# A change to a kernel

A Trainium2 kernel in raw Bass. Each change is traced through the code before it is run; then its result is given, and at the end why.

## The inputs

From the reference program:

~~~python
kernel_name = 'mk_gnn_ffn_d4_gnn_r32_2f7deb'
~~~

The reference program's inputs, by name, type and shape:

~~~text
x: float32 [625, 256]
src: int32 [10000]
dst: int32 [10000]
edge_type_2: int32 [10000]
L0_gnn_W_l: float32 [256, 256]
L0_gnn_W_r: float32 [256, 256]
L0_gnn_b_r: float32 [256]
L0_ffn_ln1_w: float32 [256]
L0_ffn_ln2_w: float32 [256]
L0_ffn_wq: float32 [256, 256]
L0_ffn_wk: float32 [128, 256]
L0_ffn_wv: float32 [128, 256]
L0_ffn_wo: float32 [256, 256]
L0_ffn_router_w: float32 [8, 256]
L0_ffn_w1: float32 [8, 682, 256]
L0_ffn_w2: float32 [8, 256, 682]
L0_ffn_w3: float32 [8, 682, 256]
L1_gnn_W_rel: float32 [2, 256, 256]
L1_gnn_b_rel: float32 [2, 256]
L1_gnn_W_ih: float32 [1024, 256]
L1_gnn_b_ih: float32 [1024]
L1_gnn_b_hh: float32 [1024]
L1_gnn_W1: float32 [128, 256]
L1_gnn_b1: float32 [128]
L1_gnn_W2: float32 [128, 128]
L1_gnn_b2: float32 [128]
L1_gnn_W3: float32 [256, 128]
L1_gnn_b3: float32 [256]
L1_ffn_gamma: float32 [256]
L1_ffn_beta: float32 [256]
L1_ffn_Wr: float32 [256, 8]
L1_ffn_br: float32 [8]
L1_ffn_W1: float32 [8, 256, 512]
L1_ffn_b1: float32 [8, 512]
L1_ffn_W2: float32 [8, 512, 256]
L1_ffn_b2: float32 [8, 256]
L2_gnn_W_u: float32 [8, 256]
L2_gnn_b_u: float32 [8]
L2_gnn_W_v: float32 [8, 256]
L2_ffn_router_w: float32 [8, 256]
L2_ffn_w1: float32 [8, 256, 256]
L2_ffn_b1: float32 [8, 256]
L2_ffn_w2: float32 [8, 256, 256]
L2_ffn_b2: float32 [8, 256]
L3_gnn_dWl1: float32 [3, 256, 256]
L3_gnn_dWr1: float32 [3, 256, 256]
L3_gnn_db1: float32 [3, 256]
L3_gnn_dWl2: float32 [3, 256, 256]
L3_gnn_dWr2: float32 [3, 256, 256]
L3_gnn_db2: float32 [3, 256]
L3_gnn_pool_w: float32 [3, 256]
L3_gnn_uWl1: float32 [2, 256, 256]
L3_gnn_uWr1: float32 [2, 256, 256]
L3_gnn_ub1: float32 [2, 256]
L3_gnn_uWl2: float32 [2, 256, 256]
L3_gnn_uWr2: float32 [2, 256, 256]
L3_gnn_ub2: float32 [2, 256]
L3_ffn_W1: float32 [256, 1024]
L3_ffn_b1: float32 [1024]
L3_ffn_Wg: float32 [1024, 8]
L3_ffn_bg: float32 [8]
L3_ffn_Wd: float32 [8, 1024, 256]
L3_ffn_bd: float32 [8, 256]
~~~

## The kernel

This version passes the check below. Parts that the changes do not touch are left out, as marked.

~~~python
from contextlib import ExitStack
import numpy as np
import concourse.bass as bass
from concourse import mybir
F32 = mybir.dt.float32
BF16 = mybir.dt.bfloat16
F16 = mybir.dt.float16
I32 = mybir.dt.int32
ALU = mybir.AluOpType
ACT = mybir.ActivationFunctionType
AX = mybir.AxisListType
N = 625
D = 256
E = 10000
TP = 125
NT = N // TP
KD = D // 128
NX = 8
HID0 = 682
M0 = -(-HID0 // 128)
FULL0 = HID0 // 128 * 128
REST0 = HID0 - FULL0
SPLIT = 64
TAIL0 = SPLIT + REST0
ET = E // TP
GE = 2
NG = ET // GE
HALVES = ((0, 375), (375, 250))
HALF_TILES = ((0, 3), (3, 5))
LEVELS = (625, 313, 157, 79)
SLOTS = 128
PICKS = {0: 2, 1: 2, 3: 1}
BLOCKS = {L: NX + (k * N - NX) // SLOTS for L, k in PICKS.items()}
MOST = max(BLOCKS.values())
WIDE0 = KD * (2 * FULL0 + TAIL0)
HID1 = 512
M1 = HID1 // 128
# ... lines 38 to 47 stand in the diff
def rounds(L, i):
    b = i % AHEAD[L]
    earlier = sum(len(range(b, BLOCKS[M], AHEAD[M])) for M in PICKS if M < L and b < AHEAD[M])
    return 16 * (earlier + i // AHEAD[L] + 1)
def loads(L, i):
    b = i % BUFFERS[L]
    earlier = sum(len(range(b, BLOCKS[M], BUFFERS[M])) for M in BUFFERS if M < L and b < BUFFERS[M])
    return 16 * (earlier + i // BUFFERS[L] + 1)
NEG = -1.0e30
def tiles(n):
    return [(t, t * TP, min(TP, n - t * TP)) for t in range(-(-n // TP))]
class Fields:
    def __init__(self, *fields):
        self.at, self.size = {}, 0
        for name, width in fields:
            self.at[name] = (self.size, width)
            self.size += width
    def __call__(self, tensor, name, parts=128):
        a, w = self.at[name]
        return tensor[0:parts, a:a + w]
CONST = Fields(("ident", 128), ("ones", 128), ("iota", 626), ("cos", NT * 64), ("sin", NT * 64),
               ("causal", TP), ("before", TP), ("before8", 64), ("groups", 2 * NG), ("cummean", 3 * 313))
ROWS = Fields(("l0_b_r", D), ("l1_b_rel", 2 * D), ("l1_b3", D))
ROWS3 = Fields(*[(f"l3_db{k}_{i}", D) for i in range(3) for k in (1, 2)],
              *[(f"l3_ub{k}_{i}", D) for i in range(2) for k in (1, 2)])
COLS = Fields(("ln1_w", KD), ("ln2_w", KD), ("b_rel", 2 * KD), ("b_ih", 6), ("b_hh", 6), ("g_b1", 1), ("g_b2", 1),
              ("gamma", KD), ("beta", KD), ("l3_b1", 8), ("b_u", 1), ("l1_br", 1), ("l3_bg", 1))
W0 = Fields(("wl", KD * D), ("wr", KD * D), ("wqkv", KD * 512), ("wo", KD * D), ("router", KD * NX))
W1 = Fields(("w_rel", 2 * KD * D), ("w_ih", KD * 768), ("w1", KD * 128), ("w2", 128), ("w3", D))
# ... lines 77 to 80 left out
def build(nc, io, out):
    with ExitStack() as ctx:
        def sb(name, shape, dt=F32):
            return ctx.enter_context(nc.sbuf_tensor(name, shape, dt))
        def sem(name):
            return ctx.enter_context(nc.semaphore(name))
# ... lines 87 to 96 left out
        XN = sb("XN", [TP, NT, D])
# ... lines 98 to 102 left out
        MB = sb("MB", [128, NT * N])
# ... lines 104 to 116 left out
            sem(x) for x in ("patterns_out", "patterns_ready", "groups_in", "tables_in"))
        src_in, dst_in, means_ready, var_taken, root_added, rms_ready = (
            sem(x) for x in ("src_in", "dst_in", "means_ready", "var_taken", "root_added", "rms_ready"))
        power = sb("power", [TP, NT])
        scratch = sb("scratch", [TP, 2 * NT * NX * NX])
        power_set, cell_in, tanh_in, tanh_in_read, tanh_out = (
            sem(x) for x in ("power_set", "cell_in", "tanh_in", "tanh_in_read", "tanh_out"))
        A0T = arena[0:TP, 0:NT * N].rearrange("p (t n) -> p t n", t=NT)
        A1T = arena[0:TP, NT * N:2 * NT * N].rearrange("p (t n) -> p t n", t=NT)
        AR = (A0T, A1T)
        PS = ctx.enter_context(nc.psum_tensor("PS", [128, 8, 512], F32))
        PF = PS[:, :, :].rearrange("p b n -> p (b n)")
        ident = CONST(const, "ident")
        ones = CONST(const, "ones")
        def wv(tensor, fields, name, k):
            return fields(tensor, name).rearrange("p (k n) -> p k n", k=k)
        const_in, w0_in, x_in, type_in, small_in, gnn3_in, w1_3_in = (
            sem(n) for n in ("const_in", "w0_in", "x_in", "type_in", "small_in", "gnn3_in", "w1_3_in"))
        slot_in = [sem(f"slot_in{b}") for b in range(2)]
        out_done = sem("out_done")
        act_full, act_free = sem("act_full"), sem("act_free")
        dve_full, dve_free = sem("dve_full"), sem("dve_free")
        chain = sem("chain")
        onehots, edge_mm = ([sem(f"{x}{d}") for d in range(NT)] for x in ("onehots", "edge_mm"))
        adj_full, adj_copied, adj_copied_act = sem("adj_full"), sem("adj_copied"), sem("adj_copied_act")
        assert GE * NG == ET
        var_ready, rstd_ready = sem("var_ready"), sem("rstd_ready")
        xn_ready = sem("xn_ready")
# ... lines 145 to 150 stand in the diff
        hid_full, hid_free, y_full, y_used = ({L: sem(f"{x}{L}") for L in (2,)}
                                              for x in ("hid_full", "hid_free", "y_full", "y_used"))
        silu_ready = sem("silu_ready")
        bsum_ready, gates_ready, cell_tanh, cell_ready = (
            sem(x) for x in ("bsum_ready", "gates_ready", "cell_tanh", "cell_ready"))
        wuv_ready, u_full, u_out, shift_ready, gat_exp, larger_ready, gat_tr, gat_pt = (
            sem(x) for x in ("wuv_ready", "u_full", "u_out", "shift_ready", "gat_exp", "larger_ready", "gat_tr",
                             "gat_pt"))
        gat_out, gat_sums, gat_turned, gat_y, gat_taken = (
            sem(x) for x in ("gat_out", "gat_sums", "gat_turned", "gat_y", "gat_taken"))
        u_in = [sem(f"u_in{b}") for b in range(2)]
        pattern_ready, numbered = sem("pattern_ready"), sem("numbered")
        chosen_ready, slots_ready, rows_ready, spill_ready, flat_out = (
            sem(x) for x in ("chosen_ready", "slots_ready", "rows_ready", "spill_ready", "flat_out"))
        xs_full, xs_taken, ys_full, ys_taken = ({L: sem(f"{x}{L}") for L in PICKS}
                                                for x in ("xs_full", "xs_taken", "ys_full", "ys_taken"))
        xs_in, ys_out = ([sem(f"{x}{b}") for b in range(max(AHEAD.values()))] for x in ("xs_in", "ys_out"))
        mixed_in = [sem(f"mixed_in{t}") for t in range(NT)]
        pair_full, pair_taken = sem("pair_full"), sem("pair_taken")
        wide_in, narrow_in = ([sem(f"{x}{b}") for b in range(2)] for x in ("wide_in", "narrow_in"))
        expert_in = [sem(f"expert_in{b}") for b in range(max(BUFFERS.values()))]
        left_taken, gnn3_used = sem("left_taken"), sem("gnn3_used")
        act1_full, act1_taken = sem("act1_full"), sem("act1_taken")
        router_in = sem("router_in")
        skip_ready, msg_ready = sem("skip_ready"), sem("msg_ready")
        rows_in, x_biased, skip_biased = sem("rows_in"), sem("x_biased"), sem("skip_biased")
        proj_full, proj_taken, inv_ready, scaled_ready = (
            sem(x) for x in ("proj_full", "proj_taken", "inv_ready", "scaled_ready"))
# ... lines 179 to 216 left out
        vv = view(MB, NT * 384, TP, NT, 128)
# ... lines 218 to 237 left out
        XL = {1: view(MB, 0, TP, 3, D), 2: view(MB, 768, TP, 2, D), 3: view(MB, 1280, TP, 1, D)}
# ... lines 239 to 306 left out
        hidden_turned = {}
# ... lines 308 to 326 left out
        def _(pe):
# ... lines 328 to 333 left out
            def dve_bank():
                if n["v"] >= 4:
                    pe.wait_ge(dve_free, n["v"] - 3)
                n["v"] += 1
                return 4 + (n["v"] - 1) % 4
            def emptied():
                pe.wait_ge(act_free, n["a"])
                pe.wait_ge(dve_free, n["v"])
            def stay_busy(bank, times):
                for _ in range(times):
                    pe.matmul(PS[:, bank, 0:128], ident, ident, start=True, stop=True)
            def transposes(src, rows_=N, wait=True, busy=0):
                ts = tiles(rows_)
                for part in (ts[:4], ts[4:]):
# ... lines 348 to 350 left out
                    if part[0][0] == 0:
                        stay_busy(banks[0], busy)
                    for t, c0, c in part:
# ... lines 354 to 356 left out
                        mm = [pe.transpose(PS[:, banks[k], c0 - part[0][1]:c0 - part[0][1] + c],
                                           src[0:c, t, k * 128:(k + 1) * 128], ident[0:c, 0:c]) for k in range(KD)]
# ... lines 359 to 475 left out
                    base = 3 * (d % 2)
                    def edge_tile(q):
                        for m in range(NT):
                            mm = pe.matmul(PS[0:TP, base + m // 2, m % 2 * 2 * TP:(m % 2 + 1) * 2 * TP],
                                           src_hot[d % 2][:, q, m * TP:(m + 1) * TP], dst_hot[d % 2][:, q, :],
                                           start=False, stop=False)
                        mm.then_inc(edge_mm[d], 1)
                    if d >= 2:
                        pe.wait_ge(adj_copied_act, d - 1)
                    if d == 0:
                        pe.wait_ge(zeros_ready, 1)
                    for b in range(3):
                        pe.matmul(PS[0:TP, base + b, 4 * TP:512], zeros[:, 0:TP], zeros[:, 0:512 - 4 * TP], start=True, stop=False)
                    for q in range(2):
                        pe.wait_ge(onehots[d], q + 1)
                        edge_tile(q)
                    with pe.Fori(0, more, 2) as i:
                        for q in range(4):
                            pe.wait_ge(onehots[d], 2 * i + (q + 3))
                            edge_tile((q + 2) % 4)
                    for b in range(3):
                        mm = pe.matmul(PS[0:TP, base + b, 4 * TP:512], zeros[:, 0:TP], zeros[:, 0:512 - 4 * TP], start=False, stop=True)
                    mm.then_inc(adj_full, 1)
                    if d + 1 < NT:
                        more = further(d + 1)
                    beside(d)
                pe.wait_ge(act_free, n["a"])
            def layer0_attention():
# ... lines 504 to 509 stand in the diff
                        mm = pe.matmul(PS[0:c, bank, :], XT[:, k, c0:c0 + c], wqkv[:, k, :],
                                       start=(k == 0), stop=(k == KD - 1))
# ... lines 512 to 524 stand in the diff
                def scores(s):
                    t, g, j = STEPS[s]
                    keys, at = (t + 1) * TP, score_at_step(s)
                    if s >= 2:
                        pe.wait_ge(probs_ready, needs_room(s) + 1)
                    for c0, c1 in ((0, min(keys, 512)), (512, keys)):
                        if c1 > c0:
                            mm = pe.matmul(PF[0:TP, at + c0:at + c1],
                                           qkT[64 * g:64 * g + 64, j, t * TP:(t + 1) * TP],
                                           qkT[64 * g:64 * g + 64, 2, c0:c1], start=True, stop=True)
                    mm.then_inc(scores_full, 1)
                def turn(s):
                    t, g, j = STEPS[s]
# ... lines 538 to 544 stand in the diff
                        if kb == 4:
                            pe.wait_ge(pt_copied, s)
                        mm = pe.transpose(PS[0:TP, bank, at:at + TP], probs[s % 4][:, kb * TP:(kb + 1) * TP],
                                          ident[0:TP, 0:TP])
                    mm.then_inc(pt_full, 1)
                def output(m):
                    t, g, j = STEPS[2 * m]
                    if m:
                        pe.wait_ge(y_taken, m)
                    if m == pairs - 1:
                        stay_busy(6, 3)
                    pe.wait_ge(pt_copied, 2 * m + 2)
                    for kb in range(t + 1):
                        mm = pe.matmul(PS[0:64, 6, 0:2 * TP], vv[:, kb, 64 * g:64 * g + 64],
                                       pT[m % 2][:, kb, :], start=(kb == 0), stop=(kb == t))
                    mm.then_inc(y_out_full, 1)
                def project(m):
                    t, k_ = STEPS[2 * m][0], LAST.index(m)
                    if k_:
                        pe.wait_ge(proj_taken, k_)
                    if k_ == NT - 1:
                        stay_busy(7, 4)
                    pe.wait_ge(y_taken, m + 1)
                    for k in range(KD):
                        mm = pe.matmul(PS[0:TP, 7, 0:D], XT[:, k, t * TP:(t + 1) * TP], wo[:, k, :],
                                       start=(k == 0), stop=(k == KD - 1))
# ... lines 571 to 585 stand in the diff
                stay_busy(bank, {0: 13, 1: 9, 3: 0}[L])
                pe.wait_ge(pattern_ready, 3)
                pe.wait_ge(chosen_ready, NTH[L] + 1)
                pe.matmul(PS[0:TP, bank, 0:(NT + 1) * NX], upper, chosen.rearrange("p t e -> p (t e)"),
                          start=True, stop=False)
                for t in range(NT):
                    later = NT - t
                    mm = pe.matmul(PS[0:TP, bank, (t + 1) * NX:(NT + 1) * NX].rearrange("p (t e) -> p t e", e=NX), ones16,
                                   chosen[:, t, :].unsqueeze(1).broadcast_to([TP, later, NX]),
                                   start=False, stop=(t == NT - 1))
                mm.then_inc(dve_full, 1)
            def slot_table(L):
                pairs = PICKS[L] * NT
                pe.wait_ge(dve_free, n["v"])
                bank = dve_bank()
                stay_busy(bank, {0: 20, 1: 20, 3: 15}[L])
                pe.wait_ge(slots_ready, NTH[L] + 1)
                for a in range(pairs):
                    mm = pe.matmul(PS[:, bank, 0:2 * BLOCKS[L]], in_slot(L)[:, a, :], values(L)[:, a, :],
                                   start=(a == 0), stop=(a == pairs - 1))
                mm.then_inc(dve_full, 1)
            def turn_rows(L, i):
                depth = AHEAD[L]
                pe.wait_ge(xs_in[i % depth], rounds(L, i))
                if i:
                    pe.wait_ge(xs_taken[L], i)
                for k in range(KD):
                    mm = pe.transpose(PS[:, 7, k * 128:(k + 1) * 128], xs_rows[L][:, i % depth, k * 128:(k + 1) * 128],
                                      ident)
                mm.then_inc(xs_full[L], 1)
            def layer0_moe():
# ... lines 617 to 622 left out
                def up(i):
# ... lines 624 to 630 left out
                    for bank, ms in enumerate(((0, 1), (2, 3), (4,))):
# ... lines 632 to 653 left out
                stay_busy(7, 16)
# ... lines 655 to 663 left out
            def moe(L, blocks, floats1):
                hid = HT[:, 0:blocks * N].rearrange("p (m n) -> p m n", m=blocks)
                per = 2 * blocks
                with pe.Fori(0, NX // 2) as i:
                    for b in range(2):
# ... lines 669 to 671 left out
                        for half, (c0, c) in enumerate(HALVES):
# ... lines 673 to 683 left out
            def feature_major(w, kk, m_blocks, src, m0=0):
                for m in range(m0, m0 + m_blocks):
                    for c0, c in HALVES:
                        bank = act_bank()
                        for k in range(kk):
                            mm = pe.matmul(PS[:, bank, 0:c], w[:, k, m * 128:(m + 1) * 128], src[:, k, c0:c0 + c],
                                           start=(k == 0), stop=(k == kk - 1))
                        mm.then_inc(act_full, 1)
            def layer1_gnn():
# ... lines 693 to 714 left out
                pe.wait_ge(dve_free, n["v"])
                stay_busy(4 + n["v"] % 4, 10)
# ... lines 717 to 727 left out
            def layer1_moe():
# ... lines 729 to 755 left out
                stay_busy(7, 15)
# ... lines 757 to 767 left out
            def layer2_gnn():
# ... lines 769 to 784 left out
                hidden_turned["uv"] = n["a"]
# ... lines 786 to 799 left out
                stay_busy(4, 10)
# ... lines 801 to 847 left out
            def layer3_gnn():
                pe.wait_ge(gnn3_in, 96)
                for i in range(3):
# ... lines 851 to 863 left out
                    pe.wait_ge(dve_free, n["v"])
                    stay_busy(4, (2, 4, 13)[i])
# ... lines 866 to 876 left out
                    for t, c0, c in ts:
                        if t == 0:
                            stay_busy(4, (2, 2, 6)[i])
# ... lines 880 to 908 left out
                src, small = XL[3], LEVELS[3]
                for i in (1, 0):
# ... lines 911 to 921 left out
                    def combine(wl, wr_, other):
                        for t, c0, c in ts:
                            bank = dve_bank()
                            parts = [(other, wr_)] + [(CMT, wl)] * (c0 < small)
                            for j, (src_, w) in enumerate(parts):
# ... lines 927 to 932 left out
                    running_mean(src, small)
# ... lines 934 to 944 left out
                    src, small = XN, rows_
                pe.sem_inc(gnn3_used, 1)
            def layer3_moe():
# ... lines 948 to 955 left out
                def turn_hidden(t):
# ... lines 957 to 962 left out
                    hidden_turned[t] = n["a"]
# ... lines 964 to 990 left out
                stay_busy(0, 32)
# ... lines 992 to 1011 left out
        def _(dve):
            n = {"v": 0, "chain": 0, "norm": 0}
            def link(ins):
                n["chain"] += 1
                ins.then_inc(chain, 1)
                dve.wait_ge(chain, n["chain"])
            def taken(ins):
                ins.then_inc(dve_free, 1)
# ... lines 1020 to 1023 left out
            def own_banks():
                dve.wait_ge(dve_free, n["v"])
# ... lines 1026 to 1032 left out
            def add_and_measure():
                for t in range(NT + 1):
                    if t < NT:
                        b = bank()
                        taken(dve.tensor_tensor(X[:, t, :], X[:, t, :], PS[0:TP, b, 0:D], ALU.add))
                    if t:
                        dve.wait_ge(dve_free, n["v"] - (t < NT))
                        ins = dve.bn_stats(stats[:, t - 1, :], X[:, t - 1, :])
                link(ins)
            def layer_norm(src, dst, signal, measured=False, times=1.0, plus=1e-5):
                mv = col[:, 64:64 + NT * 2].rearrange("p (t s) -> p t s", t=NT)
                if not measured:
                    for t in range(NT):
                        ins = dve.bn_stats(stats[:, t, :], src[:, t, 0:D])
# ... lines 1047 to 1051 left out
                for t in range(NT):
                    ins = dve.tensor_scalar(dst[:, t, 0:D], src[:, t, 0:D], mv[:, t, 0:1], col[:, 8 + t:9 + t],
# ... lines 1054 to 1081 left out
            def take_transposes(dst, rows_=N, scale=None, bias=None):
                ts = tiles(rows_)
                for part in (ts[:4], ts[4:]):
# ... lines 1085 to 1088 left out
                    if scale is None:
                        taken(dve.tensor_copy(dst[:, 0, c0:c1], PS[:, b, 0:c1 - c0]))
                    elif bias is None:
                        taken(dve.tensor_scalar(dst[:, 0, c0:c1], PS[:, b, 0:c1 - c0], scale[:, 0:1], None, ALU.mult))
                    else:
                        taken(dve.tensor_scalar(dst[:, 0, c0:c1], PS[:, b, 0:c1 - c0], scale[:, 0:1], bias[:, 0:1],
                                                ALU.mult, ALU.add))
            def take_projected(rows_):
                for t, c0, c in tiles(rows_):
                    b = bank()
                    taken(dve.tensor_copy(XWE[0:c, t, 0:D], PS[0:c, b, 0:D]))
            def take_root(rows_, bias):
                for t, c0, c in tiles(rows_):
                    b = bank()
                    taken(dve.tensor_tensor(ROOT[0:c, t, :], PS[0:c, b, 0:D], ROWS3(rows3, bias, TP)[0:c, :],
                                            ALU.add))
                own_banks()
            def sage(rows_, level, first, finish):
                ts = tiles(rows_)
                rd = 80 + 8 * level
                for t, c0, c in ts:
# ... lines 1110 to 1115 left out
                    taken(ins)
                    own_banks()
# ... lines 1118 to 1128 left out
            def gating(L):
# ... lines 1130 to 1134 left out
                taken(dve.tensor_copy(lg, PS[0:TP, b, 0:NT * NX].rearrange("p (t e) -> p t e", t=NT)))
                own_banks()
# ... lines 1137 to 1185 left out
            def routing(L):
# ... lines 1187 to 1195 left out
                if L == 1:
                    dve.wait_ge(router_in, 16)
                    taken(dve.tensor_tensor(lg, logit, l1_br.unsqueeze(1).broadcast_to([TP, NT, NX]), ALU.add))
                else:
                    taken(dve.tensor_copy(lg, logit))
                own_banks()
# ... lines 1202 to 1222 left out
                taken(dve.tensor_copy(order, PS[0:TP, b, 0:(NT + 1) * NX].rearrange("p (t e) -> p t e", e=NX)))
                own_banks()
# ... lines 1225 to 1240 left out
                for c, v in enumerate((place, blk)):
# ... lines 1242 to 1262 left out
                taken(dve.tensor_copy(table[:, 0:2 * blocks], PS[:, b, 0:2 * blocks]))
                own_banks()
# ... lines 1265 to 1304 left out
            def edges():
# ... lines 1306 to 1330 left out
                ins.then_inc(dve_free, 7)
                dve.wait_ge(dve_free, 7)
# ... lines 1333 to 1384 left out
                cut = slice((NT - 1) * TP, N)
                dve.tensor_copy(AB[:, :, 2:4, cut], PS[0:TP, 1, 0:4 * TP].rearrange("p (m r c) -> p r m c", m=2, r=2))
                dve.tensor_copy(AB[:, :, 4, cut], PS[0:TP, 2, 0:2 * TP].rearrange("p (r c) -> p r c", r=2)
                                ).then_inc(adj_copied, 1)
                dve.wait_ge(adj_copied, 1)
                both_types(NT - 1)
                finish_taken(NT - 3)
                finish_taken(NT - 2)
                dve.memset(ahead_mask[:, 0:N - TP], 0.0)
                dve.wait_ge(tables_in, 32)
                dve.tensor_copy(ahead_mask[:, N - TP:N], CONST(const, "causal", TP))
                b = bank()
                dve.wait_ge(act_free, 18)
                ins = finish(NT - 1, PS[0:TP, b, 0:D + 1])
                taken(ins)
                own_banks()
            def layer0_attention():
                layer_and_rms_norm()
                take_transposes(XT, scale=COLS(cols, "ln1_w"))
                residual_norm()
                cos = CONST(const, "cos", TP).rearrange("p (t n) -> p t n", t=NT)
                sin = CONST(const, "sin", TP).rearrange("p (t n) -> p t n", t=NT)
                for t in range(NT):
                    b = bank()
                    src = PS[0:TP, b, 0:384].rearrange("p (h n) -> p h n", h=6)
                    r0 = rope[:, 0, :].rearrange("p (h n) -> p h n", h=6)
                    r1 = rope[:, 1, :].rearrange("p (h n) -> p h n", h=6)
                    def per_head(v, n0, n1):
# ... lines 1413 to 1420 stand in the diff
                    b = bank()
                    taken(dve.tensor_copy(qkT[:, :, t * TP:(t + 1) * TP],
                                          PS[:, b, 0:375].rearrange("p (k n) -> p k n", k=3)))
                mx, nmx, rsum, rinv = (col[:, 160 + 4 * k:164 + 4 * k] for k in range(4))
                def row_max(s):
                    t, g, j = STEPS[s]
                    r, keys, at = s % 4, (t + 1) * TP, score_at_step(s)
                    dve.wait_ge(scores_full, s + 1)
                    score = PF[0:TP, at:at + keys]
                    link(dve.tensor_tensor_reduce(score, score, ahead_mask[:, N - keys:N], 1.0, -3.0e38, ALU.add, ALU.max,
                                                  mx[:, r:r + 1]))
                    if s >= 4:
                        dve.wait_ge(probs_ready, s - 3)
                    dve.tensor_scalar(nmx[:, r:r + 1], mx[:, r:r + 1], -0.125, None, ALU.mult).then_inc(nmax_ready, 1)
                def invert(s):
                    r = s % 4
                    dve.wait_ge(probs_ready, s + 1)
                    if s >= 4:
                        dve.wait_ge(scaled_ready, s - 3)
                    dve.reciprocal(rinv[:, r:r + 1], rsum[:, r:r + 1]).then_inc(inv_ready, 1)
                def take_turned(s):
                    t, g, j = STEPS[s]
                    m, near = s // 2, min(t + 1, 4)
                    dve.wait_ge(pt_full, s + 1)
                    if m >= 2:
                        dve.wait_ge(y_out_full, m - 1)
                    ins = dve.tensor_copy(pT[m % 2][:, 0:near, j * TP:(j + 1) * TP], turned(4 + j)[:, 0:near, :])
                    if t == 4:
                        ins = dve.tensor_copy(pT[m % 2][:, 4, j * TP:(j + 1) * TP], PS[0:TP, 7, j * 128:j * 128 + TP])
                    ins.then_inc(pt_copied, 1)
                def take_projected_rows(m):
                    t, k = STEPS[2 * m][0], LAST.index(m)
                    dve.wait_ge(proj_full, k + 1)
                    dve.tensor_tensor(XN[:, t, :], XN[:, t, :], PS[0:TP, 7, 0:D], ALU.add).then_inc(proj_taken, 1)
                    dve.wait_ge(proj_taken, k + 1)
                    dve.tensor_tensor_reduce(ROOT[:, t, :], XN[:, t, :], XN[:, t, :], 1.0, 0.0, ALU.mult,
                                             ALU.add, col[:, 24 + t:25 + t]).then_inc(chain, 1)
                    n["chain"] += 1
# ... lines 1459 to 1465 stand in the diff
                        if k < len(STEPS):
# ... lines 1467 to 1474 stand in the diff
                n["chain"] += 1
                take_transposes(XT, scale=COLS(cols, "ln2_w"))
                dve.memset(chosen[:, NT, :], 0.0)
                for b in range(2):
                    dve.memset(gated[b][:, M0 - 1, :], 0.0)
                routing(0)
                dve.wait_ge(xs_full[0], 1)
                take_rows(0, 0)
                for i in range(BLOCKS[0]):
                    if i >= 2:
                        dve.wait_ge(ys_full[0], i - 1)
                    for bank, ms in enumerate(((0, 1), (2, 3), (4,))):
                        if i == 0 and bank == 2:
                            dve.wait_ge(xs_full[0], 2)
                            take_rows(0, 1)
                        dve.wait_ge(silu_ready, 3 * i + bank + 1)
                        w, m = len(ms) * SLOTS, ms[0]
                        ins = dve.tensor_tensor(gated[i % 2][:, m:m + len(ms), :], swish[:, m:m + len(ms), :],
                                                PS[:, bank, w:2 * w].rearrange("p (m n) -> p m n", n=SLOTS), ALU.mult)
                        if bank == 2:
                            ins = dve.tensor_tensor(gated[i % 2][SPLIT:TAIL0, M0 - 1, :], swish[SPLIT:TAIL0, M0 - 1, :],
                                                    PS[SPLIT:TAIL0, bank, 2 * w:2 * w + SLOTS], ALU.mult)
                        ins.then_inc(pair_taken, 1)
                    if 0 < i < BLOCKS[0] - 1:
                        dve.wait_ge(xs_full[0], i + 2)
                        dve.wait_ge(pair_full, 3 * i)
                        take_rows(0, i + 1)
                mix_rows(0)
            def layer1_gnn():
# ... lines 1504 to 1507 left out
                for r in range(2):
                    for t in range(NT):
                        b = bank()
                        taken(dve.tensor_tensor(msg[r][:, t, 0:D], PS[0:TP, b, 0:D],
                                                ROWS(rows, "l1_b_rel", TP)[:, r * D:(r + 1) * D], ALU.add))
                        own_banks()
# ... lines 1514 to 1523 left out
            def layer1_moe():
# ... lines 1525 to 1542 left out
                for t in range(NT):
                    b = bank()
                    taken(dve.tensor_tensor(X[:, t, :], X[:, t, :], PS[0:TP, b, 0:D], ALU.add))
                own_banks()
                mix_rows(1)
            def layer2_gnn():
# ... lines 1549 to 1603 left out
                taken(dve.tensor_copy(vcol, PS[0:TP, b, 0:NT * 40].rearrange("p (t e) -> p t e", t=NT)[:, :, 32:40]))
                own_banks()
# ... lines 1606 to 1661 left out
            def layer3_gnn():
# ... lines 1663 to 1710 left out
                for i in (1, 0):
                    ts = tiles(LEVELS[i])
                    for t, c0, c in ts:
                        skip = SKIP[i][0:c, t, :]
                        if c0 < LEVELS[3 if i else 1]:
                            b = bank()
                            taken(dve.tensor_tensor(skip, PS[0:c, b, 0:D], skip, ALU.add))
                            own_banks()
                        dve.tensor_scalar(ROOT[0:c, t, :], skip, 0.0, None, ALU.max).then_inc(xn_ready, 1)
                    take_transposes(ST, LEVELS[i])
                    if i:
                        for t, c0, c in ts:
                            b = bank()
                            taken(dve.tensor_tensor(XN[0:c, t, :], PS[0:c, b, 0:D],
# ... lines 1725 to 1729 left out
            def layer3_moe():
# ... lines 1731 to 1747 left out
                for t in range(NT):
                    b = bank()
                    taken(dve.tensor_tensor(X[:, t, :], X[:, t, :], PS[0:TP, b, 0:D], ALU.add))
                own_banks()
# ... lines 1752 to 1765 left out
        def _(act):
# ... lines 1767 to 1783 left out
            def take_projected(rows_):
                for t, c0, c in tiles(rows_):
                    b = bank()
                    act.activation(XWE[0:c, t, 0:D], PS[0:c, b, 0:D], ACT.Copy).then_inc(act_free, 1)
# ... lines 1788 to 1800 left out
            def edges():
                total, neg_mean, squares, shift = (col[:, a:a + NT] for a in (24, 32, 40, 48))
                act.wait_ge(patterns_out, 1)
                act.activation(iota16, numbers[:, 0:626], ACT.Copy).then_inc(patterns_ready, 1)
                act.wait_ge(patterns_out, 2)
                act.activation(target16.rearrange("p d c -> p (d c)"), numbers[:, 626:626 + 2 * NT * TP], ACT.Copy
                               ).then_inc(patterns_ready, 1)
                act.wait_ge(x_in, 32)
                for t in range(NT):
                    ins = act.activation(XN[:, t, :], X[:, t, :], ACT.Copy, accum_out=total[:, t:t + 1])
                ins.then_inc(means_ready, 1)
                act.wait_ge(means_ready, 1)
                act.activation(neg_mean, total, ACT.Copy, scale=-1.0 / D).then_inc(means_ready, 1)
# ... lines 1814 to 1822 left out
                def take(dst, src):
                    b = n["a"]
                    n["a"] += 1
                    act.wait_ge(act_full, n["a"])
                    act.activation(dst, PS[0:dst.shape[0], 7 - b % 2, 0:src], ACT.Copy).then_inc(act_free, 1)
                def adjacency(d):
                    cut = slice(d * TP, (d + 1) * TP)
                    base = 3 * (d % 2)
                    act.wait_ge(adj_full, d + 1)
                    for b in range(2 if d < NT - 1 else 1):
                        ins = act.activation(AB[:, :, 2 * b:2 * b + 2, cut],
                                             PS[0:TP, base + b, 0:4 * TP].rearrange("p (m r c) -> p r m c", m=2, r=2),
                                             ACT.Copy)
                    if d < NT - 1:
                        ins = act.activation(AB[:, :, 4, cut], PS[0:TP, base + 2, 0:2 * TP].rearrange("p (r c) -> p r c", r=2),
                                             ACT.Copy)
                    ins.then_inc(adj_copied_act, 1)
                for d in range(NT):
                    adjacency(d)
                    if d == 0:
                        for k in range(KD):
                            take(XT[:, k, 0:4 * TP], 4 * TP)
                        for k in range(KD):
                            take(XT[:, k, 4 * TP:N], TP)
                    if d == 1:
                        for t in range(NT):
                            take(XWE[:, t, 0:D], D)
                    for t in {1: (0, 1), 2: (2, 3, 4)}.get(d, ()):
                        take(ROOT[:, t, :], D)
                    if d:
# ... lines 1853 to 1858 stand in the diff
                    r, keys, at = s % 4, (t + 1) * TP, score_at_step(s)
                    act.wait_ge(nmax_ready, s + 1)
                    if s >= 4:
                        act.wait_ge(pt_full, s - 3)
                    act.activation(probs[r][:, 0:keys], PF[0:TP, at:at + keys], ACT.Exp,
                                   bias=nmx[:, r:r + 1], scale=0.125, accum_out=rsum[:, r:r + 1]).then_inc(probs_ready, 1)
                def normalise(s):
                    t, g, j = STEPS[s]
                    r, keys = s % 4, (t + 1) * TP
                    act.wait_ge(inv_ready, s + 1)
                    act.activation(probs[r][:, 0:keys], probs[r][:, 0:keys], ACT.Identity,
                                   scale=rinv[:, r:r + 1]).then_inc(scaled_ready, 1)
                def take_output(m):
                    t, g, j = STEPS[2 * m]
                    act.wait_ge(y_out_full, m + 1)
                    for j in range(2):
                        ins = act.activation(XT[64 * j:64 * j + 64, g, t * TP:(t + 1) * TP],
                                             PS[0:64, 6, j * TP:(j + 1) * TP], ACT.Copy)
                    ins.then_inc(y_taken, 1)
                weigh(0)
# ... lines 1879 to 1892 stand in the diff
                for i in range(BLOCKS[0] + 1):
                    if i < BLOCKS[0]:
                        for bank, ms in enumerate(((0, 1), (2, 3), (4,))):
                            act.wait_ge(pair_full, 3 * i + bank + 1)
                            w, m = len(ms) * SLOTS, ms[0]
                            if i:
                                act.wait_ge(pair_taken, 3 * (i - 1) + bank + 1)
                            ins = act.activation(swish[:, m:m + len(ms), :],
                                                 PS[:, bank, 0:w].rearrange("p (m n) -> p m n", n=SLOTS), ACT.Silu)
                            if bank == 2:
                                ins = act.activation(swish[SPLIT:TAIL0, M0 - 1, :], PS[0:REST0, bank, 2 * w:2 * w + SLOTS],
                                                     ACT.Silu)
                            ins.then_inc(silu_ready, 1)
                    if i:
                        act.wait_ge(ys_full[0], i)
                        b = (i - 1) % AHEAD[0]
                        if i > AHEAD[0]:
                            act.wait_ge(ys_out[b], rounds(0, i - 1 - AHEAD[0]))
                        act.activation(ys[0][:, b, :], PS[:, 5 + (i - 1) % 2, 0:D],
                                       ACT.Copy).then_inc(ys_taken[0], 1)
            def layer1_gnn():
                take_transposes(XT)
                act.wait_ge(bsum_ready, 1)
                for r in range(2):
                    feature_major(KD, ACT.Relu, lambda m: ST[:, m, :],
                                  lambda m: COLS(cols, "b_rel")[:, r * KD + m:r * KD + m + 1])
                feature_major(KD, ACT.Identity, lambda m: ST[:, m, :], lambda m: 0.0)
                for m in range(6):
# ... lines 1921 to 1931 left out
            def hidden(L, blocks, at):
                hid = HT[:, 0:blocks * N].rearrange("p (m n) -> p m n", m=blocks)
                act.sem_inc(hid_free[L], 4)
                with act.Fori(0, NX // 2) as i:
                    for b in range(2):
                        for half, (c0, c) in enumerate(HALVES):
# ... lines 1938 to 1942 left out
            def turn_comb():
                for c0, c in ((0, 500), (500, 125)):
                    b = bank()
                    act.activation(combT[:, c0:c0 + c], PS[0:NX, b, 0:c], ACT.Copy).then_inc(act_free, 1)
# ... lines 1947 to 1959 left out
            def layer2_gnn():
# ... lines 1961 to 1982 left out
                def take_sums(h, part):
# ... lines 1984 to 1987 left out
                    act.activation(sums_t[:, h % 2, c0:c0 + c], PS[0:33, bank, 0:c], ACT.Copy).then_inc(gat_sums, 1)
                def take_y(h):
                    act.wait_ge(gat_turned, h + 1)
                    act.activation(heads_y[:, h * NT:(h + 1) * NT, :],
                                   PS[0:TP, h % 2, 128:128 + NT * 33].rearrange("p (t c) -> p t c", t=NT),
                                   ACT.Copy).then_inc(gat_y, 1)
# ... lines 1994 to 2009 left out
            def layer3_gnn():
                load_table(ACT.Exp)
                for i in range(3):
# ... lines 2013 to 2026 left out
                    if i < 2:
                        for t, c0, c in tiles(rows_):
                            b = bank()
                            act.activation(SKIP[i][0:c, t, :], PS[0:c, b, 0:D], ACT.Copy).then_inc(act_free, 1)
                            act.wait_ge(act_free, n["a"])
                            act.sem_inc(skip_ready, 1)
                        for t, c0, c in tiles(rows_):
                            b = bank()
                            act.activation(BM[0:c, t, 0:kept], PS[0:c, b, 0:kept], ACT.Copy).then_inc(act_free, 1)
                        for kt, k0, kc in tiles(kept):
                            b = bank()
                            act.activation(ADJ[i + 1][0:kc, kt, :], PS[0:kc, b, 0:kept],
                                           ACT.Copy).then_inc(act_free, 1)
                small = LEVELS[3]
                for i in (1, 0):
                    for which in range(2):
                        for k in range(KD):
                            b = bank()
                            act.activation(CMT[:, k, 0:small], PS[:, b, 0:small], ACT.Copy).then_inc(act_free, 1)
# ... lines 2046 to 2048 left out
            def layer3_moe():
# ... lines 2050 to 2054 left out
                def take_hidden(t):
                    for half in range(2):
                        b = bank()
                        act.activation(hidden_rows[t][:, half * 512:(half + 1) * 512], PS[0:TP, b, :],
                                       ACT.Copy).then_inc(act_free, 1)
# ... lines 2060 to 2062 left out
                for i in range(BLOCKS[3]):
# ... lines 2064 to 2066 left out
                    act.activation(xs[3][i % 2][:, 0:4, :], PS[:, 2 * (i % 2), :].rearrange("p (m n) -> p m n", m=4),
                                   ACT.Copy).then_inc(left_taken, 1)
# ... lines 2069 to 2102 left out
            pool.tensor_tensor(upper, CONST(const, "before", TP), ident[0:TP, 0:TP], ALU.add).then_inc(pattern_ready, 1)
# ... lines 2104 to 2169 left out
        def _(sp):
            def in_rows(dst, src, signal):
                for p0, p1 in ((0, 120), (120, TP)):
                    sp.dma_start(dst[p0:p1], src[p0:p1]).then_inc(signal, 16)
# ... lines 2174 to 2178 left out
            in_rows(nodes[:, 0, :], io["src"], src_in)
# ... lines 2180 to 2200 left out
            def experts(L, size):
# ... lines 2202 to 2207 left out
                sp.wait_ge(act_free, hidden_turned["uv"])
                sp.dma_start(u_rows, uvT[0:NX, :]).then_inc(u_out, 16)
                sp.wait_ge(u_out, 16)
                for b, (h0, h1) in enumerate(((1, 3), (3, NX))):
# ... lines 2212 to 2291 left out
            for t in range(NT):
                sp.wait_ge(act_free, hidden_turned[t])
# ... lines 2294 to 2309 left out
def constants():
# ... lines 2311 to 2324 left out
    put("sin", (np.sin(emb) * sign).reshape(NT, TP, 64).transpose(1, 0, 2))
# ... lines 2326 to 2336 left out
def kernel(**inputs):
# ... lines 2338 to 2359 left out
    for j, name in enumerate(("L2_gnn_b_u", "L1_ffn_br", "L3_ffn_bg")):
        per_expert[0:NX, j] = a[name]
    pre = "L3_gnn_"
    host = {
        "const": constants(),
        **{name: np.ascontiguousarray(a[key].reshape(ET, TP).T)
           for name, key in (("src", "src"), ("dst", "dst"), ("etype", "edge_type_2"))},
# ... lines 2367 to 2398 left out
~~~

## The check

Each version is built for the chip and then run in the instruction-level simulator with its race detector on. The run must end, and the outputs must be finite and agree with the reference within bounds. A version can fail by a data race, a semaphore race, a deadlock, NaN or inf, wrong values, a read of memory that it has not written, or a refusal by the build. The simulator fills memory that was never written with NaN and refuses most reads of bytes that still belong to an earlier tile.

## Change 1, to the kernel above

~~~diff
--- before.py
+++ after.py
@@ -38,10 +38,10 @@
 SIZE1 = KD * HID1 + M1 * D + M1
 M3 = 8
 HID3 = M3 * 128
-STEPS = [(t, g, j) for t in range(NT - 1, -1, -1) for g in range(2) for j in range(2)]
-LAST = [max(s for s, (u, g, j) in enumerate(STEPS) if u == t) // 2 for t in range(NT - 1, -1, -1)]
+STEPS = [(t, g, j) for t, g in ((4, 0), (4, 1), (3, 0), (0, 0), (3, 1), (0, 1), (2, 0), (1, 0), (2, 1), (1, 1)) for j in range(2)]
+LAST = [max(s for s, (u, g, j) in enumerate(STEPS) if u == t) // 2 for t in (4, 3, 0, 2, 1)]
 OPENED = [[s + 2] if s < 2 else [2 * s, 2 * s + 1] if s < 4 else [s + 4] for s in range(len(STEPS) - 4)]
-OPENED += [[] for s in range(7)]
+OPENED += [[] for s in range(9)]
 AHEAD = {0: 4, 1: 4, 3: 4}
 BUFFERS = {1: 7, 3: 9}
 NTH = {L: j for j, L in enumerate(PICKS)}
@@ -145,6 +145,7 @@
         gnn_weights_used = sem("gnn_weights_used")
         layer_done = sem("layer_done")
         zeros_ready, at_ready, rope_ready = sem("zeros_ready"), sem("at_ready"), sem("rope_ready")
+        rotated = sem("rotated")
         scores_full, nmax_ready, probs_ready = sem("scores_full"), sem("nmax_ready"), sem("probs_ready")
         pt_full, pt_copied, y_out_full, y_taken = (sem(x) for x in ("pt_full", "pt_copied", "y_out_full", "y_taken"))
         logit_ready, exp_ready, comb_ready = sem("logit_ready"), sem("exp_ready"), sem("comb_ready")
@@ -504,6 +505,7 @@
                 transposes(ROOT, busy=18)
                 emptied()
                 wqkv = wv(w0, W0, "wqkv", KD)
+                hidden_turned["qkv"] = n["v"]
                 for t, c0, c in tiles(N):
                     bank = dve_bank()
                     for k in range(KD):
@@ -512,13 +514,14 @@
                     mm.then_inc(dve_full, 1)
                 for t, c0, c in tiles(N):
                     bank = dve_bank()
-                    if t == 4:
-                        stay_busy(bank, 5)
+                    if t >= 3:
+                        stay_busy(bank, (9, 9)[t - 3])
                     pe.wait_ge(rope_ready, t + 1)
                     for k in range(3):
                         mm = pe.transpose(PS[:, bank, k * TP:(k + 1) * TP], qk[:, t, k * 128:(k + 1) * 128],
                                           ident[0:TP, 0:TP])
                     mm.then_inc(dve_full, 1)
+                stay_busy(0, 5)
                 emptied()
                 wo = wv(w0, W0, "wo", KD)
                 pairs = len(STEPS) // 2
@@ -538,7 +541,7 @@
                     if s >= 2:
                         pe.wait_ge(pt_copied, s - 1)
                     if s == 0:
-                        stay_busy(4, 12)
+                        stay_busy(4, 10)
                     pe.wait_ge(scaled_ready, s + 1)
                     for kb in range(t + 1):
                         bank, at = (4 + j, kb * 128) if kb < 4 else (7, j * 128)
@@ -571,15 +574,15 @@
                     mm.then_inc(proj_full, 1)
                 scores(0)
                 scores(1)
-                for s in range(len(STEPS) + 2):
+                for s in range(len(STEPS) + 4):
                     for opened in OPENED[s]:
                         scores(opened)
                     if s < len(STEPS):
                         turn(s)
+                    if s % 2 == 0 and s // 2 - 2 in LAST:
+                        project(s // 2 - 2)
                     if s % 2 == 0 and 2 <= s <= 2 * pairs:
                         output(s // 2 - 1)
-                    if s % 2 and (s - 3) // 2 in LAST:
-                        project((s - 3) // 2)
                 pe.wait_ge(proj_taken, NT)
             def places(L):
                 bank = dve_bank()
@@ -1413,8 +1416,8 @@
                         return v[:, t, n0:n1].unsqueeze(1).broadcast_to([TP, 6, n1 - n0])
                     dve.tensor_tensor(r0, src, per_head(cos, 0, 64), ALU.mult)
                     dve.tensor_tensor(r1[:, :, 0:32], src[:, :, 32:64], per_head(sin, 0, 32), ALU.mult)
-                    link(dve.tensor_tensor(r1[:, :, 32:64], src[:, :, 0:32], per_head(sin, 32, 64), ALU.mult))
-                    taken(dve.tensor_copy(vv[:, t, :], PS[0:TP, b, 384:512]))
+                    dve.tensor_tensor(r1[:, :, 32:64], src[:, :, 0:32], per_head(sin, 32, 64), ALU.mult).then_inc(rotated, 1)
+                    dve.wait_ge(rotated, t + 1)
                     link(dve.tensor_tensor(qk[:, t, :], rope[:, 0, :], rope[:, 1, :], ALU.add))
                     dve.sem_inc(rope_ready, 1)
                 for t in range(NT):
@@ -1459,7 +1462,7 @@
                 row_max(0)
                 row_max(1)
                 invert(0)
-                for s in range(len(STEPS) + 3):
+                for s in range(len(STEPS) + 4):
                     for opened in OPENED[s]:
                         row_max(opened)
                     for k in (range(s + 1, s + 2) if s < 3 else range(4, 6) if s == 3 else range(s + 2, s + 3)):
@@ -1467,8 +1470,9 @@
                             invert(k)
                     if s < len(STEPS):
                         take_turned(s)
-                    if s % 2 == 0 and (s - 4) // 2 in LAST:
-                        take_projected_rows((s - 4) // 2)
+                    if s % 2 == 1 and (s - 5) // 2 in LAST[:-1]:
+                        take_projected_rows((s - 5) // 2)
+                take_projected_rows(LAST[-1])
             def layer0_moe():
                 rms_norm()
                 dve.tensor_tensor(X[:, :, :], X[:, :, :], XN[:, :, :], ALU.add).then_inc(chain, 1)
@@ -1853,6 +1857,10 @@
                         take(sums[:, d - 1, :], D + 1)
             def layer0_attention():
                 take_transposes(XT, scale=COLS(cols, "ln1_w"))
+                for t in range(NT):
+                    act.wait_ge(rotated, t + 1)
+                    act.activation(vv[:, t, :], PS[0:TP, 4 + (hidden_turned["qkv"] + t) % 4, 384:512], ACT.Copy
+                                   ).then_inc(dve_free, 1)
                 nmx, rsum, rinv = (col[:, 164 + 4 * k:168 + 4 * k] for k in range(3))
                 def weigh(s):
                     t, g, j = STEPS[s]
@@ -1879,14 +1887,14 @@
                 weigh(1)
                 normalise(0)
                 for s in range(len(STEPS) + 2):
+                    if s % 2 and s >= 3:
+                        take_output((s - 3) // 2)
                     ready = [s + 1] if s < 3 else [4, 5] if s == 3 else [s + 2]
                     for j in range(2):
                         if j < len(OPENED[s]):
                             weigh(OPENED[s][j])
                         if j < len(ready) and ready[j] < len(STEPS):
                             normalise(ready[j])
-                    if s % 2 and s >= 3:
-                        take_output((s - 3) // 2)
             def layer0_moe():
                 take_transposes(XT, scale=COLS(cols, "ln2_w"))
                 gating(0)
~~~

### Trace

1. The hunks, in order.
- `STEPS` is reordered to pairs (4,0),(4,1),(3,0),(0,0),(3,1),(0,1),(2,0),(1,0),(2,1),(1,1). `LAST` follows, and `OPENED` gets nine empty entries.
- A semaphore `rotated` is added.
- PE: `hidden_turned["qkv"] = n["v"]` records the bank count before the qkv loop.
- PE: `stay_busy` is used for t>=3, on bank 0 before `emptied()`, and with 10 trips in `turn`.
- PE: the attention loop runs to len+4, and `project(s // 2 - 2)` comes before `output`.
- DVE: the `vv` copy with its `dve_free` increment goes away. The last product increments `rotated`.
- DVE: the attention loop is longer, `take_projected_rows` runs at odd s, and the last one runs after the loop.
- ACT: five `vv` copies from PSUM, each incrementing `dve_free`.
- ACT: `take_output` moves to the head of the trip.

2. Tables. The ten pairs give 20 steps. The last pair index is 1 for t=4, 4 for t=3, 5 for t=0, 8 for t=2 and 9 for t=1, so `LAST` = [1,4,5,8,9], ascending. `OPENED` has 16+9 = 25 entries. The loops index up to 23 on PE and DVE and 21 on ACT, all inside it. Steps 0 to 3 still have 625 keys and all later ones at most 500, so the two-bank scores remain the first four. `score_at_step` and `needs_room` are left out.

3. Does every project run, with a matching take? PE's `project(m)` runs at s = 2m+4: 6, 12, 14, 20, 22. `output(m)` runs at 2m+2, the last at 20. DVE takes m = 1, 4, 5, 8 at s = 2m+5 = 7, 13, 15, 21, and m = 9 after the loop. The counts are five and five, and `LAST.index(m)` gives k = 0..4 in that order on both sides.

4. Can the new order deadlock?
- At PE s=6, `project(1)` waits `y_taken` 2. That comes from `take_output(1)` at the head of ACT s=5, which needs `y_out_full` 2 from PE's `output(1)` at s=4.
- ACT s=4 needs `weigh(8)` (`row_max(8)` at DVE s=4, `scores(8)` at PE s=4) and `normalise(6)` (`invert(6)` at DVE s=4). Those are all producers no later than s=4.
- At PE s=12, `project(4)` needs `take_output(4)` at ACT s=11, which needs `output(4)` at PE s=10. DVE takes it at s=13, after PE s=12.
- At the end, `project(9)` at s=22 needs `take_output(9)` at ACT s=21, which needs `output(9)` at PE s=20. `output(9)` needs `pt_copied` 20 from DVE s=19.
The printed waits show no cycle; `needs_room` remains unseen.

5. Banks 6 and 7. `turn` writes bank 7 only for t=4, s=0..3. `project(1)` waits `y_taken` 2, which follows `output(1)` and its `pt_copied` 4, so DVE has finished reading bank 7. Later projects wait `proj_taken`. Bank 6 is rewritten only after `pe.wait_ge(y_taken, m)`. The slices of `XT` for a t are both written by pair m, since `y_taken` m+1 covers g=0 and g=1.

6. The new ACT read of PSUM. With B = `hidden_turned["qkv"]`, `dve_bank()` returns 4 + (B+t)%4, the same expression as ACT's. The operand is 125 by 128 fp32, PSUM to SBUF, legal for ScalarE. Does it collide with DVE on that bank? DVE's last read of the bank carries `.then_inc(rotated, 1)`, and ACT waits t+1; DVE then works on the next bank. The Trainium skill's PSUM page makes two engines on one bank and quadrant an error even for two reads, so this wait matters, and it closes the pair. The name `"qkv"` is set while the PE body is traced, before ACT's.

7. `rope` and `vv`. Removing `link` takes the chain wait, but `dve.wait_ge(rotated, t + 1)` stands in front of the add that reads both halves. `vv` is read by PE in `output`, after `emptied()` has waited for the full `dve_free` count B+10, which needs all five ACT increments. `stay_busy(0,5)` writes bank 0 while only banks 4 to 7 are in play, after the earlier `emptied()`.

8. Who increments `dve_free` now? Through the qkv loop it is ACT, once per `vv` copy. In the following loop it is DVE, by `taken(dve.tensor_copy(qkT...` . PE's waits are `pe.wait_ge(dve_free, n["v"] - 3)`. By hand, from B:
- qkv t=4 has n = B+4 and waits B+1: only vv0 can give it.
- Transposes t=0 have n = B+5 and wait B+2: vv0 and vv1, since no qkT copy can exist yet.
- Transposes t=1 have n = B+6 and wait B+3: meant as vv0, vv1, vv2.
- t=2 waits B+4, t=3 waits B+5, t=4 waits B+6.

9. Can a qkT copy fill the count at t=1? DVE copies qkT0 after its five rotations and after `dve_full` for transposes t=0. Transposes t=0 need `rope_ready` 1 and `dve_free` B+2. Neither DVE nor PE has by then waited for vv2, vv3 or vv4: `rotated` goes from DVE to ACT only, and `link` waits on DVE's own `chain`. The body of DVE's `bank()` is left out; its callers pair it with PE's `dve_full`. So the set {vv0, vv1, qkT0} reaches B+3 with vv2 still pending.

10. What would that wait then permit? Transposes t=1 take bank 4+(B+6)%4, the same bank as qkv t=2, whose columns 384:512 vv2 reads. PE would write 0:375 of that bank while ACT reads it, a bank conflict in the sense of the skill's PSUM page. Could ACT's lead exclude it? ACT's copies are likely finished early, as each follows one rotation while DVE has several more operations. That is timing, and the architecture page says engines run in parallel and synchronise only through semaphores. The t=2 and t=3 waits have the same defect with qkT0 and qkT1 against vv3 and vv4.

11. Before the change the same ten increments all came from DVE in one program order, so the count named the copy. Now two engines add to one counter with no order between vv2..vv4 and qkT0, qkT1.

12. Weighing. The attention reorder traces cleanly, apart from the unseen score placement. The fault met first is the `dve_free` wait for transposes t=1, which different increments can meet. It is there on every schedule as a semaphore ambiguity, whereas the actual bank overlap needs a late ACT. The forecast is that the race detector reports a semaphore race; a data race report on banks 4 to 7 is the next possibility.

Verdict before the run: it fails with a semaphore race (chance of passing: 24 in 100).

### Result

The version failed with a semaphore race.

~~~text
SemaphoreRace: DVE (I-5164) increments semaphore 131:dve_free from 15 to 16 and is not ordered after PE (I-582)'s wait for it >= 13, which can be met by Activation (I-7305) (incremented it to 13) and also by this update: on hardware the wait may pass after either.
~~~

## Trying a fix

Step 9 found this fault. With B = 10, PE's wait for 13 is the one before transposes t=1, Activation's 13 is vv2, and DVE's 15 to 16 is the first `qkT` copy, which nothing orders after vv2.

~~~diff
--- before.py
+++ after.py
@@ -1421,4 +1421,5 @@
                     link(dve.tensor_tensor(qk[:, t, :], rope[:, 0, :], rope[:, 1, :], ALU.add))
                     dve.sem_inc(rope_ready, 1)
+                own_banks()
                 for t in range(NT):
                     b = bank()
~~~

`own_banks()` makes DVE wait for B+5, hence for all five `vv` copies, before any `qkT` increment. Every PE wait from B+1 to B+5 then has one meaning. The copies need only `rotated`, so no cycle arises. The count rests on the partly unseen `bank()`. The unseen score placement under the reordered `STEPS` could still hide a second fault, and that is the larger risk. Chance of passing: 77 in 100.

The patched version passed the check.

The patched version passed, so the added order removes the reported race and no further fault showed; it was not run on a chip. It cures the fault: all ten `dve_free` increments again come in one order. While `dve_free` stays shared, a DVE wait for fewer than all five `vv` copies would not do, since the waits for B+4 and B+5 need vv3 and vv4 too. It gives up the overlap of the first `qkT` copy with late `vv` copies. `bank()` was partly a guess.

## Why change 1 failed

The rule: a wait is a semaphore race if an increment that is ordered neither after it nor after the increments it counted could also satisfy it. Before the change all ten increments came from DVE in one program order, so each count named its copy.

A chip could be harmed: PE would write the bank that vv2 still reads, and the Trainium skill's PSUM page makes a TensorE write with a ScalarE read of one bank and quadrant an error even at disjoint columns. That overlap is not run.

The trace in hindsight. Steps 8 and 9 decided it. One clause of step 5 does not hold: "both written by pair m". `take_output(m)` writes `XT[64 * j:64 * j + 64, g, ...]` for one g only; for t=3 the g=0 slice is from pair 2 and g=1 from pair 4, both covered by `y_taken` 5. The body of `bank()`, which step 9 named as left out, evidently held no wait that orders vv2 before qkT0; the result settles that doubt. The bank overlap of step 10 is the consequence of the same fault, and the patched version removes it. `score_at_step` and `needs_room`, left open in steps 2 and 4, gave no failure in the patched version.

To carry over. When one engine takes over some of the increments of a counter that another engine keeps raising, check for each wait whether increments of the second engine can stand in for a pending one of the first, and whether something orders those increments after the wait or after the increments that it counted.
